# A change to a kernel

A Trainium2 kernel in Tile for eight cores. Each change is traced through the code before it is run; then its result is given, and at the end why.

## The inputs

From the reference program:

~~~python
kernel_name = 'mk_conv_preact_d2_conv_nchw128_r2_985831'
~~~

The reference program's inputs, by name, type and shape, before any split over the cores:

~~~text
x: bfloat16 [16, 64, 64, 64]
L0_conv_w_in: bfloat16 [128, 64]
L0_conv_b_in: bfloat16 [128]
L0_conv_kg_w1: bfloat16 [128, 128]
L0_conv_kg_b1: bfloat16 [128]
L0_conv_kg_w2: bfloat16 [1152, 128]
L0_conv_kg_b2: bfloat16 [1152]
L0_conv_w_out: bfloat16 [64, 128]
L0_conv_b_out: bfloat16 [64]
L1_conv_w_off: bfloat16 [18, 64, 3, 3]
L1_conv_b_off: bfloat16 [18]
L1_conv_w_mask: bfloat16 [9, 64, 3, 3]
L1_conv_b_mask: bfloat16 [9]
L1_conv_w_def: bfloat16 [64, 64, 3, 3]
L1_conv_w_1x1: bfloat16 [64, 91, 1, 1]
L1_conv_b_1x1: bfloat16 [64]
L1_conv_bn_gamma: bfloat16 [64]
L1_conv_bn_beta: bfloat16 [64]
L1_conv_bn_mean: bfloat16 [64]
L1_conv_bn_var: bfloat16 [64]
~~~

## The kernel

This version passes the check below.

~~~python
import contextlib
import numpy as np
import ml_dtypes
import concourse.bass as bass
import concourse.tile as tile
from concourse import mybir
BF = mybir.dt.bfloat16
F32 = mybir.dt.float32
U16 = mybir.dt.uint16
ACT = mybir.ActivationFunctionType
OP = mybir.AluOpType
RNG = 5
MAGIC = 12582912.0
PX = 4096
RING = 6
def input_shard_spec():
    return {"x": (("core_a", "core_b", "hbm"), None, None, None)}
def _first_group(a, ti):
    return (2 * a + ti - 1 - RNG) // 6
def _groups(a, ti):
    lo, hi = 2 * a + ti - 1 - RNG, 2 * a + ti + RNG
    g0 = _first_group(a, ti)
    return [(n, g0 + n) for n in range(3) if 0 <= g0 + n <= 10 and 6 * (g0 + n) <= hi and 6 * (g0 + n) + 5 >= lo]
def _last_group(qd):
    qd = min(qd, 7)
    return max(g for i in range(4) for ti in range(3) for _, g in _groups(4 * qd + i, ti))
def _consts():
    p = np.arange(128)
    bf = ml_dtypes.bfloat16
    ident = np.eye(128)
    sa = np.zeros((32, 128))
    sb = np.zeros((32, 128))
    for lane in range(128):
        b, r, q = lane // 64, lane // 32 % 2, lane % 32
        base = 12 * b + 6 * r
        for hl in range(2):
            sa[base + hl, lane] = 2.0 * (1 + q)
            sb[base + hl, lane] = 2.0 * (1 - q)
            w = 2 if q else 4
            sa[base + w + hl, lane] = -2.0
            sb[base + w + hl, lane] = 2.0
    sa = np.tile(sa, (4, 1))
    sb = np.tile(sb, (4, 1))
    wpk = np.zeros((128, 32))
    for i in range(128):
        wpk[i, (127 - i) // 4] = 16.0 ** ((127 - i) % 4)
    perm = np.zeros((128, 27))
    for t in range(9):
        perm[2 * t, t] = 0.5
        perm[2 * t + 1, 9 + t] = 1.0
        perm[18 + t, 18 + t] = 1.0
    cor = np.zeros((128, 256))
    for t in range(9):
        oob = np.zeros((64, 64))
        for y in range(64):
            for x in range(64):
                oob[y, x] = not (0 <= y + t // 3 - 1 < 64 and 0 <= x + t % 3 - 1 < 64)
        c = np.zeros(256)
        cc = oob[:, [0, 63]].copy()
        cc[0] = 0
        cc[63] = 0
        c[0:128] = -cc.reshape(-1)
        c[128:192] = -oob[0]
        c[192:256] = -oob[63]
        cor[t] = cor[64 + t] = c
    cb = np.concatenate([ident, sa, sb, wpk, perm, cor], axis=1).astype(bf)
    pair = np.where((p[:, None] // 2) == (p[None, :] // 2), 0.5, 0.0)
    a = np.arange(32)
    k = np.arange(9)
    yb = (2 * a[None, :, None] + (p[:, None, None] >= 64) + (k // 3)[None, None, :] - 1) * 0.5 - 0.5
    xb = (p[:, None] % 64) + (k % 3)[None, :] - 1.0
    pg = np.zeros((128, 1))
    for c in range(108):
        pg[c] = 8 * 4369.0 * (c // 6 % 2)
    cf = np.concatenate([pair, yb.reshape(128, -1), xb, pg], axis=1).astype(np.float32)
    cn = np.zeros((3, 32, 9))
    for n in range(3):
        for aa in range(32):
            for kk in range(9):
                cn[n, aa, kk] = 3 * (_first_group(aa, kk // 3) + n) - 1
    cn = np.broadcast_to(cn.reshape(1, -1), (128, 864)).astype(bf)
    return cb, cf, np.ascontiguousarray(cn)
def kernel(tc, ins, outs):
    _body(tc, ins, outs, False)
def _body(tc, ins, outs, solo):
    nc = tc.nc
    pe, dve, act, pool, sp = nc.tensor, nc.vector, nc.scalar, nc.gpsimd, nc.sync
    cb_np, cf_np, cn_np = _consts()
    cb_d = nc.inline_tensor(cb_np, name="c_bf")
    cf_d = nc.inline_tensor(cf_np, name="c_f32")
    cn_d = nc.inline_tensor(cn_np, name="c_cn")
    far_d = nc.dram_tensor("far_tags_scratch", [8, 2, 108, 128], U16)
    tags_d = nc.dram_tensor("tags_scratch", [8, 2, 108, 128], U16)
    pid = None if solo else {e.engine: e.partition_id() for e in (pool, sp)}
    of = outs[0][:, :, :, :].rearrange("b c h w -> (b c) (h w)")
    gat = None if solo else [nc.dram_tensor(f"gathered{q}", [128, 8, 512], BF) for q in range(8)]
    es = contextlib.ExitStack()
    with tc.manual_schedule(engines={mybir.EngineType.PE, mybir.EngineType.Activation, mybir.EngineType.DVE}), es:
        cst = es.enter_context(tc.sbuf_pool(name="cst", bufs=1))
        X1 = cst.tile([128, PX], F32, name="X1")
        G1S = cst.tile([128, 66, 64], BF, name="G1S")
        CB = cst.tile([128, cb_np.shape[1]], BF, name="CB")
        CF = cst.tile([128, cf_np.shape[1]], F32, name="CF")
        CN = cst.tile([128, 3, 288], BF, name="CN")
        ident = CB[:, 0:128]
        SA = CB[:, 128:256]
        SB = CB[:, 256:384]
        WPK = CB[:, 384:416]
        PERM = CB[0:27, 416:443]
        COR = CB[:, 443:699]
        PAIR = CF[:, 0:128]
        YB = CF[:, 128:416].rearrange("p (a k) -> p a k", a=32)
        XB = CF[:, 416:425]
        PG = CF[0:108, 425:426]
        ONE = cst.tile([128, 1], F32, name="ONE")
        NRNG = cst.tile([128, 1], F32, name="NRNG")
        warm_act = cst.tile([128, 1], F32, name="warm_act")
        WD = cst.tile([128, 2, 576], BF, name="WD")
        WOM = cst.tile([128, 64], BF, name="WOM")
        B54 = cst.tile([128, 54], F32, name="B54")
        EB = cst.tile([128, 32, 2, 64], BF, name="EB")
        OFF = cst.tile([128, 32, 2, 27], F32, name="OFF")
        M = cst.tile([128, 32, 9, 2], F32, name="M")
        TG = [[cst.tile([128, 27, 4, 32], U16, name=f"TG{b}_{s}") for s in range(2)] for b in range(2)]
        RTs = [cst.tile([128, 8, 3, 128], BF, name=f"RT{s}") for s in range(2)]
        ZB = [cst.tile([128, 2, 4, 576], BF, name=f"Z{s}") for s in range(RING)]
        G02 = [ZB[RING - 2 + e][:].rearrange("p b s f -> p (b s f)")[:, 0:4224].rearrange("p (h w) -> p h w", w=64) for e in range(2)]
        with tc.sbuf_pool(name="s1", bufs=1) as s1:
            ps1_cm = tc.psum_pool(name="ps1", bufs=2)
            ps1 = ps1_cm.__enter__()
            def stp(shape, dt, nm):
                return ps1.tile(shape, dt, name=nm, tag="setup")
            X = s1.tile([128, PX], BF, name="X")
            xf = ins["x"][:, :, :, :].rearrange("b c h w -> (b c) (h w)")
            for i in range(4):
                (sp if i % 2 == 0 else act).dma_start(out=X[:, i * 1024:(i + 1) * 1024], in_=xf[:, i * 1024:(i + 1) * 1024])
            sp.dma_start(out=CB[:], in_=cb_d[:, :])
            WI = s1.tile([128, 2, 64], BF, name="WI")
            act.dma_start(out=WI[:, 0, :], in_=ins["L0_conv_w_in"][:, :])
            act.dma_start(out=WI[:, 1, :], in_=ins["L0_conv_w_in"][:, :])
            KW1 = s1.tile([128, 128], BF, name="KW1")
            sp.dma_start(out=KW1[:], in_=ins["L0_conv_kg_w1"][:, :])
            KW2 = s1.tile([128, 9, 128], BF, name="KW2")
            act.dma_start(out=KW2[:], in_=ins["L0_conv_kg_w2"][:, :].rearrange("(c t) h -> c t h", t=9))
            sp.dma_start(out=CF[:], in_=cf_d[:, :])
            cols_b = s1.tile([128, 4], BF, name="cols_b")
            cols = s1.tile([128, 4], F32, name="cols")
            sp.dma_start(out=cols_b[:, 0:1], in_=ins["L0_conv_b_in"][:].unsqueeze(1))
            act.dma_start(out=cols_b[:, 1:2], in_=ins["L0_conv_kg_b1"][:].unsqueeze(1))
            for b in range(2):
                pool.dma_start(out=cols_b[64 * b:64 * b + 64, 2:3], in_=ins["L0_conv_b_out"][:].unsqueeze(1))
            B2 = s1.tile([1, 1152], BF, name="B2")
            sp.dma_start(out=B2[:], in_=ins["L0_conv_kg_b2"][:].unsqueeze(0))
            binr = s1.tile([128, 128], BF, name="binr")
            act.dma_start(out=binr[:], in_=ins["L0_conv_b_in"][:].partition_broadcast(128))
            WOT0 = s1.tile([64, 128], BF, name="WOT0")
            pool.dma_start(out=WOT0[:], in_=ins["L0_conv_w_out"][:, :])
            W27r = s1.tile([27, 576], BF, name="W27r")
            pool.dma_start(out=W27r[0:18, :], in_=ins["L1_conv_w_off"][:, :, :, :].rearrange("k c i j -> k (c i j)"))
            pool.dma_start(out=W27r[18:27, :], in_=ins["L1_conv_w_mask"][:, :, :, :].rearrange("k c i j -> k (c i j)"))
            b27c = s1.tile([27, 1], BF, name="b27c")
            pool.dma_start(out=b27c[0:18, :], in_=ins["L1_conv_b_off"][:].unsqueeze(1))
            pool.dma_start(out=b27c[18:27, :], in_=ins["L1_conv_b_mask"][:].unsqueeze(1))
            W1 = s1.tile([64, 91], BF, name="W1")
            pool.dma_start(out=W1[:], in_=ins["L1_conv_w_1x1"][:, :, :, :].rearrange("o i a b -> o (i a b)"))
            WDF = s1.tile([64, 576], BF, name="WDF")
            pool.dma_start(out=WDF[:], in_=ins["L1_conv_w_def"][:, :, :, :].rearrange("o c i j -> o (c i j)"))
            bnb = s1.tile([64, 5], BF, name="bnb")
            for i, nm in enumerate(["gamma", "beta", "mean", "var"]):
                pool.dma_start(out=bnb[:, i:i + 1], in_=ins["L1_conv_bn_" + nm][:].unsqueeze(1))
            pool.dma_start(out=bnb[:, 4:5], in_=ins["L1_conv_b_1x1"][:].unsqueeze(1))
            pool.dma_start(out=CN[:], in_=cn_d[:, :].rearrange("p (n a) -> p n a", n=3))
            ones = s1.tile([1, 128], BF, name="ones")
            ones9 = s1.tile([128, 1], BF, name="ones9")
            nhalf = s1.tile([128, 1], F32, name="nhalf")
            XP = s1.tile([128, 66, 66], BF, name="XP")
            W27 = s1.tile([128, 9, 54], BF, name="W27")
            W1s = s1.tile([64, 192], BF, name="W1s")
            mxn = s1.tile([128, 2], F32, name="mxn")
            dve.memset(nhalf[:], -0.5)
            dve.memset(ONE[:], 1.0)
            dve.memset(NRNG[:], -RNG / 2)
            dve.memset(ones[:], 1.0)
            dve.memset(ones9[:], 1.0)
            dve.memset(mxn[:], 0.0)
            for e in (0, 65):
                dve.memset(XP[:, e, :], 0.0)
                dve.memset(XP[:, :, e:e + 1], 0.0)
                dve.memset(G1S[:, e, :], 0.0)
                for g in G02:
                    dve.memset(g[:, e, :], 0.0)
            dve.memset(G02[0][:, :, 0:1], 0.0)
            dve.memset(G02[1][:, :, 63:64], 0.0)
            pool.memset(W27[:], 0.0)
            pool.memset(W1s[:], 0.0)
            for b in range(2):
                pool.memset(WD[64 * (1 - b):64 * (1 - b) + 64, b, :], 0.0)
            def warm(n):
                wt = ps1.tile([128, 256], F32, name="warm", tag="wo")
                for _ in range(n):
                    pe.matmul(wt[:], lhsT=ident, rhs=CB[:, 0:256], start=True, stop=True)
            def gn_stats(st, nm):
                mv = s1.tile([128, 2], F32, name=nm + "mv")
                dve.bn_aggr(mv[:], st[:].rearrange("p a b -> p (a b)"))
                dve.scalar_tensor_tensor(mv[:, 1:2], mv[:, 0:1], mv[:, 0:1], mv[:, 1:2], op0=OP.mult, op1=OP.add)
                pp = stp([128, 2], F32, nm + "pp")
                pe.matmul(pp[:], lhsT=PAIR, rhs=mv[:], start=True, stop=True)
                warm(25 if nm == "g1" else 20)
                gm = s1.tile([128, 4], F32, name=nm + "gm")
                dve.tensor_copy(gm[:, 0:2], pp[:])
                dve.scalar_tensor_tensor(gm[:, 2:3], gm[:, 0:1], gm[:, 0:1], gm[:, 1:2], op0=OP.mult, op1=OP.subtract)
                dve.tensor_scalar(gm[:, 2:3], gm[:, 2:3], -1.0, 0.0, op0=OP.mult, op1=OP.max)
                dve.tensor_scalar(gm[:, 2:3], gm[:, 2:3], 1e-5, None, op0=OP.add)
                pool.tensor_tensor(gm[:, 2:3], gm[:, 2:3], nhalf[:], op=OP.pow)
                dve.scalar_tensor_tensor(gm[:, 3:4], gm[:, 0:1], -1.0, gm[:, 2:3], op0=OP.mult, op1=OP.mult)
                return mv, gm
            st1 = s1.tile([128, 8, 6], F32, name="st1")
            for i in range(8):
                dve.bn_stats(st1[:, i, :], X[:, 512 * i:512 * i + 512])
            warm(7)
            w_inT = s1.tile([128, 128], F32, name="w_inT")
            t0 = stp([128, 128], BF, "t0")
            pe.transpose(t0[:], WI[:].rearrange("p a b -> p (a b)"), ident)
            act.copy(w_inT[:], t0[:])
            w1T = s1.tile([128, 128], F32, name="w1T")
            t1 = stp([128, 128], BF, "t1")
            pe.transpose(t1[:], KW1[:], ident)
            act.copy(w1T[:], t1[:])
            w2T = s1.tile([128, 9, 128], BF, name="w2T")
            for h in range(2):
                n = 5 - h
                t3 = stp([128, n, 128], BF, "t3")
                for i in range(n):
                    pe.transpose(t3[:, i, :], KW2[:, 5 * h + i, :], ident)
                act.copy(w2T[:, 5 * h:5 * h + n, :], t3[:])
            warm(4)
            w_outT = s1.tile([128, 64], BF, name="w_outT")
            t2 = stp([128, 64], BF, "t2")
            pe.transpose(t2[:], WOT0[:], ident[0:64, 0:64])
            act.copy(w_outT[:], t2[:])
            pool.tensor_copy(cols[:, 0:3], cols_b[:, 0:3])
            bo2 = cols[:, 2:3]
            mv1, gm1 = gn_stats(st1, "g1")
            for b in range(2):
                h = slice(64 * b, 64 * b + 64)
                dve.tensor_scalar(mxn[h, b:b + 1], mv1[h, 0:1], gm1[h, 2:3], gm1[h, 3:4], op0=OP.mult, op1=OP.add)
            for i in range(4):
                dst = XP[:, 1 + 16 * i:17 + 16 * i, 1:65]
                src = X[:, 1024 * i:1024 * i + 1024].rearrange("p (h w) -> p h w", w=64)
                act.activation(dst, src, ACT.Identity, scale=gm1[:, 2:3], bias=gm1[:, 3:4])
            pl = stp([128, 2], F32, "pl")
            pe.matmul(pl[:], lhsT=w_inT[:], rhs=mxn[:], start=True, stop=True)
            pooled = s1.tile([128, 2], F32, name="pooled")
            dve.tensor_scalar(pooled[:], pl[:], cols[:, 0:1], None, op0=OP.add)
            warm(5)
            hp = stp([128, 2], F32, "hp")
            pe.matmul(hp[:], lhsT=w1T[:], rhs=pooled[:], start=True, stop=True)
            hc = s1.tile([128, 2], F32, name="hc")
            dve.tensor_scalar(hc[:], hp[:], cols[:, 1:2], 0.0, op0=OP.add, op1=OP.max)
            warm(6)
            HB = s1.tile([128, 2, 2, 64], BF, name="HB")
            hcb = hc[:].unsqueeze(2).to_broadcast([128, 2, 64])
            dve.tensor_copy(HB[:, 0], hcb)
            dve.tensor_tensor(HB[:, 1], hcb, HB[:, 0], op=OP.subtract)
            Mt = s1.tile([128, 9, 128], BF, name="Mt")
            KBr = s1.tile([128, 9, 128], BF, name="KBr")
            KB = s1.tile([128, 128], BF, name="KB")
            b2v = B2[:].rearrange("p (c t) -> p t c", t=9)
            kps = []
            for i in range(3):
                kp = ps1.tile([128, 3, 128], F32, name="kp", tag=f"y{i % 2}")
                for hl in range(2):
                    pe.matmul(kp[:], lhsT=HB[:, hl].rearrange("p b c -> p (b c)"), rhs=w2T[:, 3 * i:3 * i + 3, :], start=hl == 0, stop=False)
                pe.matmul(kp[:], lhsT=ones[:], rhs=b2v[:, 3 * i:3 * i + 3, :], start=False, stop=True)
                dve.tensor_tensor(Mt[:, 3 * i:3 * i + 3, :], kp[:], w_inT[:].unsqueeze(1).to_broadcast([128, 3, 128]), op=OP.mult)
                kps.append(kp)
            for i in range(3):
                dve.tensor_tensor(KBr[:, 3 * i:3 * i + 3, :], kps[i][:], binr[:].unsqueeze(1).to_broadcast([128, 3, 128]), op=OP.mult)
            for b in range(2):
                sp.dma_start(out=KB[64 * b:64 * b + 9, :], in_=KBr[64 * b:64 * b + 1, :, :])
            mb = s1.tile([128, 2], F32, name="mb")
            st2 = s1.tile([128, 8, 6], F32, name="st2")
            ysl = {}
            def conv(ch):
                ys = [ps1.tile([128, 8, 64], F32, name=f"y{b}", tag=f"y{b}") for b in range(2)]
                for t in range(9):
                    ti, tj = divmod(t, 3)
                    for b in range(2):
                        pe.matmul(ys[b][:], lhsT=Mt[64 * b:64 * b + 64, t, :],
                                  rhs=XP[64 * b:64 * b + 64, 8 * ch + ti:8 * ch + ti + 8, tj:tj + 64], start=t == 0, stop=False)
                if ch == 0:
                    for b in range(2):
                        mp = stp([128, 1], F32, "mp")
                        pe.matmul(mp[:], lhsT=KB[64 * b:64 * b + 9, :], rhs=ones9[64 * b:64 * b + 9, :], start=True, stop=True)
                        dve.tensor_copy(mb[:, b:b + 1], mp[:])
                for b in range(2):
                    kb, rows = KB[64 * b:64 * b + 9, :], slice(64 * b, 64 * b + 9)
                    for e in range(2):
                        if ch == 7 * e:
                            pe.matmul(ys[b][:, 7 * e, :], lhsT=kb, rhs=COR[rows, 128 + 64 * e:192 + 64 * e], start=False, stop=False)
                    pe.matmul(ys[b][:, :, 0:64:63], lhsT=kb, rhs=COR[rows, 16 * ch:16 * ch + 16], start=False, stop=True)
                hms = []
                for b in range(2):
                    hm = s1.tile([128, 512], BF, name="hm", bufs=4)
                    act.activation(hm[:], ys[b][:].rearrange("p a c -> p (a c)"), ACT.Mish, bias=mb[:, b:b + 1])
                    hms.append(hm)
                ysl[ch] = hms
            def proj(ch):
                op_ = ps1.tile([128, 512], F32, name="wo", tag="wo")
                for b in range(2):
                    pe.matmul(op_[64 * b:64 * b + 64, :], lhsT=w_outT[:], rhs=ysl[ch][b][:], start=True, stop=True)
                xs = X1[:, 512 * ch:512 * ch + 512]
                dve.scalar_tensor_tensor(xs, op_[:], bo2, X[:, 512 * ch:512 * ch + 512], op0=OP.add, op1=OP.add)
                dve.bn_stats(st2[:, ch, :], xs)
            bn = s1.tile([64, 8], F32, name="bn")
            W1aT = s1.tile([64, 64], BF, name="W1aT")
            bcol = s1.tile([64, 128], BF, name="bcol")
            ebs = s1.tile([128, 64], BF, name="ebs")
            wdv = WDF[:].rearrange("o (c t) -> o t c", t=9)
            def wprep0():
                pool.tensor_copy(bn[:, 0:5], bnb[:])
                pool.tensor_scalar(bn[:, 5:6], bn[:, 3:4], 1e-5, None, op0=OP.add)
                pool.tensor_tensor(bn[:, 5:6], bn[:, 5:6], nhalf[0:64, :], op=OP.pow)
                pool.tensor_tensor(bn[:, 5:6], bn[:, 5:6], bn[:, 0:1], op=OP.mult)
                pool.tensor_tensor(bn[:, 6:7], bn[:, 4:5], bn[:, 2:3], op=OP.subtract)
                pool.tensor_tensor(bn[:, 6:7], bn[:, 6:7], bn[:, 5:6], op=OP.mult)
                pool.tensor_tensor(bn[:, 6:7], bn[:, 6:7], bn[:, 1:2], op=OP.add)
                pool.tensor_tensor(bn[:, 7:8], bn[:, 5:6], bn[:, 5:6], op=OP.add)
                pool.tensor_copy(bcol[:], bn[:, 6:7].to_broadcast([64, 128]))
                bbc = s1.tile([27, 128], BF, name="bbc")
                pool.tensor_copy(bbc[:], b27c[:].to_broadcast([27, 128]))
                w27p = stp([128, 9, 27], F32, "w27p")
                w27v = W27r[:].rearrange("o (c t) -> o t c", t=9)
                for b in range(2):
                    for t in range(9):
                        pe.matmul(w27p[64 * b:64 * b + 64, t, :], lhsT=w27v[:, t, :], rhs=PERM, start=True, stop=True)
                b54p = stp([128, 27], F32, "b54p")
                pe.matmul(b54p[:], lhsT=bbc[:], rhs=PERM, start=True, stop=True)
                for b in range(2):
                    act.copy(W27[64 * b:64 * b + 64, :, 27 * b:27 * b + 27], w27p[64 * b:64 * b + 64])
                    act.copy(B54[:, 27 * b:27 * b + 27], b54p[:])
                act.activation(W1s[:, 0:64], W1[:, 0:64], ACT.Copy, scale=bn[:, 5:6])
                act.activation(W1s[:, 160:169], W1[:, 64:82:2], ACT.Copy, scale=bn[:, 7:8])
                act.activation(W1s[:, 169:178], W1[:, 65:82:2], ACT.Copy, scale=bn[:, 5:6])
                act.activation(W1s[:, 178:187], W1[:, 82:91], ACT.Copy, scale=bn[:, 5:6])
            def wprep1():
                t5 = stp([128, 2, 64], BF, "t5")
                pe.transpose(t5[0:64, 0, :], W1s[:, 0:64], ident[0:64, 0:64])
                pe.transpose(t5[:, 1, :], W1s[:, 64:192], ident[0:64, 0:64])
                act.copy(W1aT[:], t5[0:64, 0, :])
                act.copy(WOM[:], t5[:, 1, :])
                ebp = stp([128, 64], F32, "ebp")
                pe.matmul(ebp[:], lhsT=bcol[:], rhs=ident[0:64, 0:64], start=True, stop=True)
                act.copy(ebs[:], ebp[:])
                pool.tensor_copy(EB[:].rearrange("p a b o -> p (a b) o"), ebs[:].unsqueeze(1).to_broadcast([128, 64, 64]))
            def wprep2():
                for k0, k1 in ((0, 5), (5, 9)):
                    wp = stp([128, k1 - k0, 64], F32, "wp")
                    for k in range(k0, k1):
                        for b in range(2):
                            pe.matmul(wp[64 * b:64 * b + 64, k - k0, :], lhsT=wdv[:, k, :], rhs=W1aT[:], start=True, stop=True)
                    for b in range(2):
                        h = slice(64 * b, 64 * b + 64)
                        act.copy(WD[h, b, 64 * k0:64 * k1], wp[h].rearrange("p k o -> p (k o)"))
            def zeros():
                for s in range(RING - 2):
                    pool.memset(ZB[s][:, :, 0, :], 0.0)
                for s in range(2):
                    pool.memset(RTs[s][:], 0.0)
                    for b in range(2):
                        pool.memset(TG[b][s][64 * (1 - b):64 * (1 - b) + 64], 0)
            fillers = {1: [zeros], 2: [wprep0], 4: [wprep1], 5: [wprep2]}
            conv(0)
            for ch in range(8):
                if ch < 7:
                    conv(ch + 1)
                for u in fillers.get(ch, []):
                    u()
                proj(ch)
            warm(18)
            _, gm2 = gn_stats(st2, "g2")
            ps1_cm.__exit__(None, None, None)
            ps_o = es.enter_context(tc.psum_pool(name="ps_o", bufs=2, reuse_waits="tile"))
            ps_m = es.enter_context(tc.psum_pool(name="ps_m", bufs=4, reuse_waits="tile"))
            ps_b = es.enter_context(tc.psum_pool(name="ps_b", bufs=2, reuse_waits="tile"))
            cuts = [0, 17, 33, 49, 64]
            sc, bi = gm2[:, 2:3], gm2[:, 3:4]
            x1v = X1[:].rearrange("p (h w) -> p h w", w=64)
            def apply(i):
                src, r = x1v[:, cuts[i]:cuts[i + 1]], slice(1 + cuts[i], 1 + cuts[i + 1])
                act.activation(G1S[:, r, :], src, ACT.Identity, scale=sc, bias=bi)
                dve.tensor_scalar(G02[0][:, r, 1:64], src[:, :, 0:63], sc, bi, op0=OP.mult, op1=OP.add)
                (pool if i >= 1 else dve).tensor_scalar(G02[1][:, r, 0:63], src[:, :, 1:64], sc, bi, op0=OP.mult, op1=OP.add)
            shifted = [G02[0], G1S[:], G02[1]]
            opts = {}
            def off_mm(c):
                opts[c] = opt = (ps_b if c < 2 else ps_o).tile([128, 8, 54], F32, name="opt", tag="pb" if c < 2 else "O")
                for i in range(8):
                    a = 8 * c + i
                    for t in range(9):
                        ti, tj = divmod(t, 3)
                        pe.matmul(opt[:, i, :], lhsT=shifted[tj][:, 2 * a + ti:2 * a + ti + 2, :],
                                  rhs=W27[:, t, :], start=t == 0, stop=t == 8)
            def off_evac(c):
                oc = OFF[:, 8 * c:8 * c + 8]
                dve.tensor_tensor(oc.rearrange("p a b k -> p a (b k)"), opts[c][:], B54[:].unsqueeze(1).to_broadcast([128, 8, 54]), op=OP.add)
            def off_mask(c):
                oc = OFF[:, 8 * c:8 * c + 8]
                act.activation(M[:, 8 * c:8 * c + 8], oc[:, :, :, 18:27].rearrange("p a b k -> p a k b"), ACT.Sigmoid)
            evac_n = [0]
            early = [True]
            def evac(out, in_):
                evac_n[0] += 1
                if not early[0] and evac_n[0] % 3 == 0:
                    dve.tensor_copy(out, in_)
                else:
                    act.copy(out, in_)
            def zgen_units(g, slot=None):
                zb = ZB[g % RING if slot is None else slot]
                def unit(sl, h, b):
                    def run():
                        j = 3 * g + sl
                        zp = ps_m.tile([128, 288], F32, name="zp", tag="m")
                        pe.matmul(zp[:], lhsT=G1S[:, 1 + 2 * j:3 + 2 * j, :],
                                  rhs=WD[:, b, 288 * h:288 * h + 288], start=True, stop=True)
                        evac(zb[:, b][:, 1 + sl, 288 * h:288 * h + 288], zp[:])
                    return run
                def zero(sl):
                    def run():
                        for b in range(2):
                            pool.memset(zb[:, b][:, 1 + sl, :], 0.0)
                    return run
                us = []
                for sl in range(3):
                    if 3 * g + sl >= 32:
                        us.append(zero(sl))
                    else:
                        us += [unit(sl, h, b) for h in range(2) for b in range(2)]
                return us
            zs, later = [], []
            for g in range(_last_group(0) + 1):
                for at, u in enumerate(zgen_units(g)):
                    (zs if at % 4 < 2 else later).append(u)
            def zpop(k):
                for u in zs[:k]:
                    u()
                del zs[:k]
            for c in range(4):
                apply(c)
            for c in range(4):
                off_mm(c)
                zpop((0, 4, 6, 3)[c])
        s2 = es.enter_context(tc.sbuf_pool(name="s2", bufs=1, reuse_waits="tile"))
        off_evac(0)
        chunks = [(0, 1), (1, 1), (2, 2), (4, 2), (6, 2)]
        chunk_of = {q: (i, q - q0) for i, (q0, nq) in enumerate(chunks) for q in range(q0, q0 + nq)}
        def prep_units(c, far=None):
            q0, nq = chunks[c] if far is None else (c, 1)
            a0, na = 4 * q0, 4 * nq
            F = 18 * na
            oc = OFF[:, a0:a0 + na]
            mc = M[:, a0:a0 + na].rearrange("p a k b -> p (a k b)")
            RT = RTs[c % 2 if far is None else 1][:, 0:na]
            first = c < 2 or far is not None
            groups = CN[:, :, 9 * a0:9 * a0 + 9 * na] if far is None else far[:]
            td = tags_d if far is None else far_d
            def t_(name, shape, dt=F32):
                return s2.tile([128] + shape, dt, name=name, tag=f"{name}{nq}" if far is None else f"far_{name}", bufs=2 if first and far is None else 1)
            V = {}
            def akb(t):
                return t.rearrange("p (a k b) -> p a k b", a=na, k=9)
            def u_y():
                z, f = t_("z", [F]), t_("f", [F])
                j = t_("j", [2, F], BF)
                dve.tensor_tensor(akb(z[:]), oc[:, :, :, 0:9].rearrange("p a b k -> p a k b"),
                                  YB[:, a0:a0 + na].unsqueeze(3).to_broadcast([128, na, 9, 2]), op=OP.add)
                dve.tensor_scalar(f[:], z[:], MAGIC, MAGIC, op0=OP.add, op1=OP.subtract)
                dve.tensor_tensor(z[:], z[:], f[:], op=OP.subtract)
                dve.scalar_tensor_tensor(j[:, 0], z[:], 0.0, f[:], op0=OP.is_ge, op1=OP.add)
                dve.tensor_copy(j[:, 1], f[:])
                V.update(z=z, j=j)
            def u_w():
                z, VW = V["z"], t_("VW", [F, 2, 3])
                dve.scalar_tensor_tensor(z[:], z[:], -1.0, z[:], op0=OP.mult, op1=OP.max)
                dve.tensor_tensor(VW[:, :, 0, 0], z[:], mc, op=OP.mult)
                dve.scalar_tensor_tensor(VW[:, :, 1, 0], mc, 0.5, VW[:, :, 0, 0], op0=OP.mult, op1=OP.subtract)
                V.update(VW=VW)
            def u_x():
                xc, H4, fx = t_("xc", [F]), t_("H4", [F, 2], BF), t_("fx", [F, 2])
                dve.tensor_tensor(akb(xc[:]), oc[:, :, :, 9:18].rearrange("p a b k -> p a k b"),
                                  XB.unsqueeze(1).unsqueeze(3).to_broadcast([128, na, 9, 2]), op=OP.add)
                for v in range(2):
                    dve.tensor_scalar(H4[:, :, v], xc[:], 32.0 - v, 4.0, op0=OP.is_ge, op1=OP.mult)
                V.update(fx=fx, H4=H4, xc=xc)
            def u_vw():
                VW, fx = V["VW"], V["fx"]
                dve.scalar_tensor_tensor(fx[:], V["H4"][:], -8.0, V["xc"][:].unsqueeze(2).to_broadcast([128, F, 2]), op0=OP.mult, op1=OP.add)
                dve.tensor_tensor(VW[:, :, :, 1:3], VW[:, :, :, 0:1].to_broadcast([128, F, 2, 2]),
                                  fx[:].unsqueeze(2).to_broadcast([128, F, 2, 2]), op=OP.mult)
            def rt(hl):
                return RT.rearrange("p a j (g q) -> p (a j) g q", g=4)[:, :, 0:3, hl:24:2]
            def vwv():
                return V["VW"][:].rearrange("p (a j g b) r i -> p (a j) g (b r i)", a=na, j=3, g=3, b=2)
            def u_hi():
                act.copy(rt(0), vwv())
            def u_om():
                act.copy(RT[:, :, 0:2, 96:114], oc[:, :, :, 0:18])
                act.copy(RT[:, :, 0:2, 114:123], M[:, a0:a0 + na].rearrange("p a k b -> p a b k"))
            def u_lo():
                (dve if first else pool).tensor_tensor(rt(1), vwv(), rt(0), op=OP.subtract)
            def u_t1():
                t1 = t_("t1", [2, 3, 9 * na, 2], BF)
                for r in range(2):
                    (dve if first else pool).tensor_tensor(
                        t1[:, r], V["j"][:, r].rearrange("p (ak b) -> p ak b", b=2).unsqueeze(1).to_broadcast([128, 3, 9 * na, 2]),
                        groups.unsqueeze(3).to_broadcast([128, 3, 9 * na, 2]), op=OP.subtract)
                V.update(t1=t1)
            def u_t2():
                t1, t2 = V["t1"], t_("t2", [2, 3, 9 * na, 2], BF)
                f1 = t1[:].rearrange("p r n c b -> p (r n c b)")
                dve.tensor_scalar(f1, f1, 0.0, None, op0=OP.max)
                dve.scalar_tensor_tensor(t2[:].rearrange("p r n c b -> p (r n c b)"), f1, 3.0, f1, op0=OP.is_le, op1=OP.mult)
                V.update(t2=t2, T=t_("T", [2, 9 * na, 2, 2, 3], BF))
            def u_T(r, v):
                def run():
                    eng = pool if (r, v) in (((0, 0),) if first else ((0, 0), (0, 1), (1, 0))) else dve
                    eng.tensor_tensor(V["T"][:, :, :, r, v, :].rearrange("p b c n -> p c b n"),
                                      V["t2"][:, r].rearrange("p n c b -> p c b n"),
                                      V["H4"][:, :, v].rearrange("p (c b) -> p c b", b=2).unsqueeze(3).to_broadcast([128, 9 * na, 2, 3]), op=OP.add)
                return run
            def u_tag():
                tp = ps_m.tile([108, 2, na, 32], F32, name="tp", tag="m")
                T = V["T"][:].rearrange("p b (a k) r v n -> p b a (k r v n)", k=9)
                for b in range(2):
                    for i in range(na):
                        pe.matmul(tp[:, b, i, :], lhsT=T[:, b, i], rhs=WPK, start=True, stop=True)
                tgs = s2.tile([108, 2, nq, 128], U16, name="tgs", tag=f"tgs{nq}" if far is None else "far_tgs", bufs=2 if far is None else 1)
                act.activation(tgs[:].rearrange("p b q e -> p (b q e)"), tp[:].rearrange("p b a e -> p (b a e)"), ACT.Identity, bias=PG)
                for b in range(2):
                    sp.dma_start(out=td[q0:q0 + nq, b].rearrange("q p e -> p q e"), in_=tgs[:, b])
            Ts = [u_T(r, v) for r in range(2) for v in range(2)]
            return [u_y, u_x, u_t1, u_t2] + Ts + [u_w, u_vw, u_hi, u_om, u_lo, u_tag]
        Rt = {}
        def tag_loads(qd, far=False):
            slot, td = (1, far_d) if far else (qd % 2, tags_d)
            for x0, x1, v in ((1, 32, 0), (0, 1, 1)):
                for b in range(2):
                    tg = TG[b][slot]
                    for r in range(2):
                        src = td[qd, b].rearrange("(k r v n) e -> r v k (n e)", k=9, r=2, v=2)
                        lo = 64 * b + 32 * r
                        sp.dma_start(out=tg[lo + x0:lo + x1].rearrange("p (k n) t e -> p k (n t e)", k=9),
                                     in_=src[r, v].partition_broadcast(x1 - x0))
        def r_units(qd, far=False):
            rt_, at = (RTs[1], 0) if far else (RTs[chunk_of[qd][0] % 2], 4 * chunk_of[qd][1])
            def unit(j):
                def run():
                    if j == 0:
                        Rt[qd] = s2.tile([128, 3, 512], BF, name="R", tag="far_R" if far else "R", bufs=1 if far else 2)
                    rp = ps_m.tile([128, 4, 128], BF, name="rp", tag="m")
                    for i in range(4):
                        pe.transpose(rp[:, i, :], rt_[:, at + i, j, :], ident)
                    evac(Rt[qd][:, j, :], rp[:].rearrange("p a b -> p (a b)"))
                return run
            return [unit(j) for j in range(3)]
        Ot, Ss, pas, pbs = {}, {}, {}, {}
        def init_o(qd):
            Ot[qd] = O = ps_o.tile([128, 4, 2, 64], F32, name="O", tag="O")
            pe.matmul(O[:], lhsT=ident, rhs=EB[:, 4 * qd:4 * qd + 4], start=True, stop=False)
            for b in range(2):
                for i in range(4):
                    pe.matmul(O[:, i, b, :], lhsT=Rt[qd][96:128, b, 128 * i:128 * i + 128], rhs=WOM[96:128, :], start=False, stop=False)
        steps = [(qd, k) for qd in range(8) for k in range(9)]
        def do_pa(s):
            qd, k = steps[s]
            j, g = divmod(k, 3)
            pas[s] = ps_m.tile([128, 512], F32, name="pa", tag="m")
            pe.matmul(pas[s][:], lhsT=SA[32 * g:32 * g + 32, :], rhs=Rt[qd][32 * g:32 * g + 32, j, :], start=True, stop=True)
        def do_pb(s):
            qd, k = steps[s]
            j, g = divmod(k, 3)
            pbs[s] = ps_b.tile([128, 512], F32, name="pb", tag="pb")
            pe.matmul(pbs[s][:], lhsT=SB[32 * g:32 * g + 32, :], rhs=Rt[qd][32 * g:32 * g + 32, j, :], start=True, stop=True)
        def pair_ab(s):
            for i in range(s, s + 2):
                do_pa(i)
            for i in range(s, s + 2):
                do_pb(i)
            for i in range(s, s + 2):
                do_s(i)
        def do_s(s):
            sa_ = s2.tile([128, 512], BF, name="sa_", tag="sa_", bufs=3)
            S = s2.tile([128, 512], BF, name="S", tag="S", bufs=6)
            act.activation(sa_[:], pas.pop(s)[:], ACT.Relu)
            dve.scalar_tensor_tensor(S[:], pbs.pop(s)[:], 0.0, sa_[:], op0=OP.max, op1=OP.min)
            Ss[s] = S
        def sparse(s, i0, i1):
            qd, k = steps[s]
            S, O = Ss[s], Ot[qd]
            for i in range(i0, i1):
                gl = _groups(4 * qd + i, k // 3)
                for b in range(2):
                    for gi, (n, gg) in enumerate(gl):
                        last = k == 8 and i == 3 and b == 1 and gi == len(gl) - 1
                        pe.matmul_sparse(O[:, i, b, :], lhsT=S[:, 128 * i:128 * i + 128], tags=TG[b][qd % 2][:, 3 * k + n, i, :],
                                         rhs=ZB[gg % RING][:, b][:, :, 64 * k:64 * k + 64], start=False, stop=last)
        def far_flag():
            big = s2.tile([128, 32, 2, 9], BF, name="big")
            hit = s2.tile([128, 2], F32, name="hit")
            dy = OFF[:, :, :, 0:9]
            for e, sign in enumerate((1.0, -1.0)):
                act.activation(big[:], dy, ACT.Relu, scale=sign, bias=NRNG[:], accum_out=hit[:, e:e + 1])
            cnt = ps_m.tile([1, 1], F32, name="cnt", tag="m")
            for e in range(2):
                pe.matmul(cnt[:], lhsT=hit[:, e:e + 1], rhs=ONE[:], start=e == 0, stop=e == 1)
            flag = s2.tile([1, 1], F32, name="flag")
            act.copy(flag[:], cnt[:])
            return flag[:].bitcast(mybir.dt.int32)
        def far_pass(kept):
            far = s2.tile([128, 3, 36], BF, name="far")
            for sl in range(3):
                pool.memset(ZB[3 + sl][:, :, 0, :], 0.0)
            for m in range(4):
                for n in range(3):
                    dve.memset(far[:, n, :], float(3 * (3 * m + n) - 1))
                    if 3 * m + n <= 10:
                        for u in zgen_units(3 * m + n, 3 + n):
                            u()
                for qd in range(8):
                    us = prep_units(qd, far)
                    for u in us:
                        u()
                    tag_loads(qd, True)
                    for u in r_units(qd, True):
                        u()
                    O = ps_o.tile([128, 4, 2, 64], F32, name="O", tag="O")
                    eb = EB[:, 4 * qd:4 * qd + 4]
                    todo = [(k, i, b, n) for k in range(9) for i in range(4) for b in range(2) for n in range(3)
                            if 3 * m + n <= 10 and 3 * m + n not in [g for _, g in _groups(4 * qd + i, k // 3)]]
                    pe.matmul(O[:], lhsT=ident, rhs=eb, start=True, stop=not todo)
                    for k in range(9):
                        if any(t[0] == k for t in todo):
                            do_pa(9 * qd + k)
                            do_pb(9 * qd + k)
                            do_s(9 * qd + k)
                        for t in todo:
                            if t[0] == k:
                                _, i, b, n = t
                                pe.matmul_sparse(O[:, i, b, :], lhsT=Ss[9 * qd + k][:, 128 * i:128 * i + 128], tags=TG[b][1][:, 3 * k + n, i, :],
                                                 rhs=ZB[3 + n][:, b][:, :, 64 * k:64 * k + 64], start=False, stop=t == todo[-1])
                    act.copy(eb, O[:])
            Rt.clear()
            Rt.update(kept)
        SOt = {}
        def send(cc, qd, oq):
            if solo:
                sp.dma_start(out=of[0:128, 512 * qd:512 * qd + 512], in_=oq[:])
            else:
                cc.remote_dma_broadcast_einops(gat[qd][:, :, :], oq[:], remote_sem=cc.sems[qd], repeat="R p f -> S p R f")
        def fetch(cc, qds, eng):
            if not solo:
                for q in qds:
                    cc.wait_inc(cc.sems[q], 16, acquire=[gat[q][:, :, :]])
                for arm in tc.Switch({eng.engine: pid[eng.engine]}, 8):
                    if arm == 0:
                        for q in qds:
                            eng.dma_start(out=of[:, 512 * q:512 * q + 512].rearrange("(r p) f -> p r f", p=128), in_=gat[q][:, :, :])
        def finish_units(cc, qd):
            def u1():
                SO = s2.tile([128, 4, 128], BF, name="SO", tag="SO", bufs=2)
                act.activation(SO[:].rearrange("p a b -> p (a b)"), Ot.pop(qd)[:].rearrange("p a b o -> p (a b o)"), ACT.Silu)
                SOt[qd] = SO
            def u2():
                fp = ps_m.tile([128, 4, 128], BF, name="fp", tag="m")
                for i in range(4):
                    pe.transpose(fp[:, i, :], SOt[qd][:, i, :], ident)
                sl = slice(512 * qd, 512 * qd + 512)
                oq = s2.tile([128, 512], BF, name="oq", tag="oq", bufs=4)
                dve.tensor_tensor(oq[:], fp[:].rearrange("p a b -> p (a b)"), X1[:, sl], op=OP.add)
                send(cc, qd, oq)
            return [u1, u2]
        def main(cc):
            main_(cc)
        def main_(cc):
            zdone = _last_group(0) + 1
            p0, p1 = prep_units(0), prep_units(1)
            def run(us):
                for u in us:
                    u()
            run(p0[:8])
            off_mask(0)
            off_evac(1)
            off_mask(1)
            p0[-1]()
            tag_loads(0)
            run(p0[8:10])
            off_evac(2)
            off_evac(3)
            run(p0[10:12])
            flag = far_flag()
            run(p0[12:-1])
            zpop(3)
            run(r_units(0))
            off_mask(2)
            off_mask(3)
            act.activation(warm_act[:], ONE[:], ACT.Silu)
            run(p1[:8])
            with tc.If(nc.values_load(flag) == 0, preferred_fallthrough_block=False) as near:
                pass
            with near.Else():
                far_pass(dict(Rt))
            early[0] = False
            init_o(0)
            pair_ab(0)
            zpop(6)
            pair_ab(2)
            zpop(100)
            n = len(steps)
            zq = later
            pend = {s: [] for s in range(n + 1)}
            side = {s: [] for s in range(n + 1)}
            def sp_put(table, qd, slots, units):
                for at, u in zip(slots, units):
                    table[9 * qd + at].append(u)
            sp_put(side, 0, (0, 0, 0, 1, 1), p1[8:-1])
            sp_put(pend, 0, (0,), p1[-1:])
            for c, q, slots in ((2, 0, (3, 4, 5, 6, 7, 7, 7, 7, 7, 8, 8, 9, 9, 10)),
                                (3, 1, (2, 3, 4, 5, 6, 6, 6, 6, 10, 11, 12, 13, 14, 10)),
                                (4, 3, (2, 3, 4, 5, 6, 6, 6, 6, 10, 11, 12, 13, 14, 10))):
                us = prep_units(c)
                sp_put(side, q, slots[:-1], us[:-1])
                sp_put(pend, q, slots[-1:], us[-1:])
            for qd in range(8):
                if qd < 7:
                    sp_put(pend, qd, (2, 3, 4), r_units(qd + 1))
                    sp_put(side, qd, (2,), [lambda q=qd + 1: tag_loads(q)])
                if qd > 0:
                    f1, f2 = finish_units(cc, qd - 1)
                    sp_put(side, qd, (0,), [f1])
                    sp_put(pend, qd, (int(qd < 7),), [f2])
                if qd == 4:
                    sp_put(side, qd, (6,), [lambda: fetch(cc, (0, 1, 2), pool)])
            zlast = 10
            for s in range(n):
                qd, k = steps[s]
                if k == 0:
                    while zdone <= zlast and zdone - RING < (8 * qd - 6) // 6 and zdone <= _last_group(qd + 1 + min(qd, 1)):
                        zq += zgen_units(zdone)
                        zdone += 1
                if s == 1:
                    for r in range(RING - 2, RING):
                        pool.memset(ZB[r][:, :, 0, :], 0.0)
                for _ in range(1 + (qd == 0)):
                    if zq:
                        zq.pop(0)()
                if s % 2 == 0 and s + 2 < n:
                    for i in range(s + 2, s + 4):
                        if steps[i][1] == 0:
                            init_o(steps[i][0])
                    if s + 4 < n:
                        pair_ab(s + 4)
                for u in side[s]:
                    u()
                sparse(s, 0, 2)
                for _ in range(1 + (qd == 0)):
                    if zq:
                        zq.pop(0)()
                for u in pend[s]:
                    u()
                sparse(s, 2, 4)
            for u in finish_units(cc, 7):
                u()
            fetch(cc, (3, 4, 5, 6, 7), sp)
        if solo:
            main(None)
        else:
            with tc.collective(replica_groups=[list(range(8))], shared_outs=[g[:, :, :] for g in gat], sems=8) as cc:
                main(cc)
~~~

## The check

Each version is built for the chip and then run in the instruction-level simulator with its race detector on. The run must end, and the outputs must be finite and agree with the reference within bounds. A version can fail by a data race, a semaphore race, a deadlock, NaN or inf, wrong values, a read of memory that it has not written, or a refusal by the build. The simulator fills memory that was never written with NaN and refuses most reads of bytes that still belong to an earlier tile. Tile gives a tile its slot at its first write; tiles of one tag take their slots in the order in which the code first writes them, while other ready work may be reordered; a deadlock over slots is found when the kernel is built.

## Change 1, to the kernel above

~~~diff
--- before.py
+++ after.py
@@ -411,7 +411,7 @@
             early = [True]
             def evac(out, in_):
                 evac_n[0] += 1
-                if not early[0] and evac_n[0] % 3 == 0:
+                if not early[0] and evac_n[0] % (3 if evac_n[0] > 80 else 6) == 0:
                     dve.tensor_copy(out, in_)
                 else:
                     act.copy(out, in_)
@@ -724,8 +724,8 @@
                     table[9 * qd + at].append(u)
             sp_put(side, 0, (0, 0, 0, 1, 1), p1[8:-1])
             sp_put(pend, 0, (0,), p1[-1:])
-            for c, q, slots in ((2, 0, (3, 4, 5, 6, 7, 7, 7, 7, 7, 8, 8, 9, 9, 10)),
-                                (3, 1, (2, 3, 4, 5, 6, 6, 6, 6, 10, 11, 12, 13, 14, 10)),
+            for c, q, slots in ((2, 0, (2, 3, 8, 11, 13, 13, 13, 13, 4, 5, 6, 7, 7, 16)),
+                                (3, 1, (8, 9, 10, 11, 12, 12, 12, 12, 13, 14, 15, 16, 16, 17)),
                                 (4, 3, (2, 3, 4, 5, 6, 6, 6, 6, 10, 11, 12, 13, 14, 10))):
                 us = prep_units(c)
                 sp_put(side, q, slots[:-1], us[:-1])
@@ -733,7 +733,7 @@
             for qd in range(8):
                 if qd < 7:
                     sp_put(pend, qd, (2, 3, 4), r_units(qd + 1))
-                    sp_put(side, qd, (2,), [lambda q=qd + 1: tag_loads(q)])
+                    sp_put(side, qd, (8 if qd == 1 else 2,), [lambda q=qd + 1: tag_loads(q)])
                 if qd > 0:
                     f1, f2 = finish_units(cc, qd - 1)
                     sp_put(side, qd, (0,), [f1])
~~~

### Trace

1. Hunk 1 alters `evac`: the modulus becomes 6 until `evac_n[0]` exceeds 80, then 3. It touches the DVE/ACT choice for copies of `zp` and `rp` out of PSUM tag "m". Hunk 2 alters slots for `prep_units(2)` and `prep_units(3)`: s2 tags ending in "2", `RTs[0]`, `RTs[1]`, `tgs2`, `tags_d`. Hunk 3 moves `tag_loads(2)` from at=2 to at=8 in quad 1: `TG[b][0]`.

2. Hunk 1: which values of `evac_n` meet the new modulus? `early[0] = False` follows `far_pass(dict(Rt))`, whose Else body is always traced. It calls `zgen_units` for groups 0 to 10: 32 slices of 4 units give 128 calls, and 8 quads of 3 `r_units` give 24. The counter is past 152 before `early[0]` is cleared, so the modulus is always 3 where it is used. The hunk picks no different engine at all.

3. Unit order is y, x, t1, t2, T×4, w, vw, hi, om, lo, tag. For c=2 (base 0) the new steps are y 2, x 3, w 4, vw 5, hi 6, om 7, lo 7, t1 8, t2 11, T 13, tag in pend 16. Is anything read through `V` before it is set? `u_w` needs z (step 2). `u_vw` needs VW (4), H4, xc and fx (3). `u_t1` needs j (2). `u_T` needs t2 and T from 11 and H4 from 3. `u_tag` needs T from 13. `u_w` overwrites z in place, but j was taken inside `u_y`. Each producer comes first, including the pairs om/lo, which share step 7 after hi at 6.

4. c=3 (base 9): y 17, x 18, t1 19, t2 20, T 21, w 22, vw 23, hi 24, om 25, lo 25, tag in pend 26. This is the natural order with w before vw; the largest index, 26, lies inside tables of 73 entries.

5. Tags such as `z2`, `j2`, `T2` have one buffer. Could chunk 3 write one while chunk 2 still needs it? Chunk 2's last uses are z at 4, VW at 7, j at 8, t1 at 11, H4 and t2 at 13, T at pend 16. Chunk 3 starts at 17, and its T is first written at 21. Chunk 4 keeps base 27, y at 29, after chunk 3's tag at 26. No lifetimes cross, so no in-order engine waits for a release it must itself issue later.

6. `RTs[0]`: chunk 2 writes at 6 and 7, after `r_units(0)`, which ran before the loop. `r_units(2)` transposes at pend 11, 12, 13 and `r_units(3)` at 20 to 22; chunk 4 writes hi at 39. `RTs[1]`: chunk 1 is read at pend 2 to 4, chunk 3 writes at 24 and 25, and `r_units(4)` reads at 29 to 31. For Rt, `pair_ab(18)` runs at s=14 and `init_o(2)` at s=16, both after pend 13.

7. Does `tag_loads(2)` precede its tags? `u_tag` for quads 2 and 3 is now in pend 16, so the old at=2 (s=11) would have been too early; hunk 3 puts the load at 9+8=17. Side 17 follows pend 16, so the DRAM write is traced before the read and Tile gets a read-after-write edge, the same adjacency as 10 and 11 before. `tag_loads(3)` is at s=20. `tag_loads(4)` is at 29 against 26, and `tag_loads(6)` at 47 against chunk 4's tag at 37. `tag_loads(1)` stays at side 2.

8. `TG[b][0]`: quad 0's sparse matmuls end at s=8, the load is at 17, and quad 2's first read is `sparse(18, 0, 2)`. That read may stall PE while the DMA lands. The DMA chain is PE `tp` matmuls at 16, ACT `tgs`, SP store, SP load; none needs a PE instruction after 17, so no cycle arises.

9. PSUM tag "m" has 4 buffers. `tp` is [108, 2, 8, 32] fp32, 2048 bytes, one bank, consumed at once by ACT. Its PE matmuls at 16 wait for Pool and DVE T work of s=13. Pool there needs t2 (DVE, 11) and H4 (DVE, 18 steps ahead of nothing later), so the T work depends only on earlier instructions.

10. Correction to step 9's wording: H4 comes from `u_x` at s=3. The Pool `u_lo` at 7 needs ACT `u_hi` at 6, also earlier. Pool's `fetch` at s=42 is unmoved.

11. No operand shape or engine changes, and space is unchanged. The riskiest new access is the load of quad 2's tags; `(8 if qd == 1 else 2,)` puts it one step after the store. No fault was found, so the forecast is a pass.

Verdict before the run: it passes the check (chance of passing: 94 in 100).

### Result

The version passed the check.

## Why change 1 passed

A near version deadlocked:

~~~text
concourse.bass_interp.DeadlockException: Deadlock detected!
Tile H4_11789 (needed by I-11792, InstTensorScalarPtr from kernel.py::493) is waiting for a slot of tag 'H42' of pool 's2' (bufs=1); all of that tag's slots are held by H4_11396.
If the tiles on a line above must be live at the same time, raise bufs= for their tag or give some of them another tag.
Core 0, ins I-11793, InstTensorScalarPtr from kernel.py::493 deadlocked waiting for instruction I-11792, InstTensorScalarPtr from kernel.py::493 to start in instruction I-11793
[cut]
~~~

From that version to this one:

~~~diff
--- before.py
+++ after.py
@@ -726,5 +726,5 @@
             sp_put(pend, 0, (0,), p1[-1:])
             for c, q, slots in ((2, 0, (2, 3, 8, 11, 13, 13, 13, 13, 4, 5, 6, 7, 7, 16)),
-                                (3, 1, (2, 3, 4, 5, 6, 6, 6, 6, 10, 11, 12, 13, 14, 10)),
+                                (3, 1, (8, 9, 10, 11, 12, 12, 12, 12, 13, 14, 15, 16, 16, 17)),
                                 (4, 3, (2, 3, 4, 5, 6, 6, 6, 6, 10, 11, 12, 13, 14, 10))):
                 us = prep_units(c)
~~~

Moving chunk 2's tag work later stretches the life of `H4`. For chunks of two quads its tag is `H42` in pool `s2`, and `bufs=2 if first and far is None else 1` gives it one slot. With slots `(2, 3, 8, 11, 13, 13, 13, 13, ...)`, chunk 2 writes `H4` at step 3 and last reads it in the `u_T` units at step 13.

The near version kept chunk 3 at `(2, 3, 4, ...)` with base 9, so its `u_x` is issued at step 12. That `dve.tensor_scalar(H4[:, :, v], ...)` needs the slot, but its release depends on `u_T` at step 13, and the (1,1) unit of `u_T` stands later on the same in-order, manually scheduled DVE. This matches the message: `H4_11789` waits for a slot "held by H4_11396". The stall was found in the build, so nothing reached a chip.

The line `(3, 1, (8, 9, 10, 11, 12, ...` issues chunk 3's `u_x` at step 18, after step 13. Its first write of `T` moves from 15 to 21, after chunk 2's tag unit at 16. In the kernel before the change, chunk 2's `u_T` was at step 7, its last `H4` reader `u_vw` at 8, and chunk 3's `u_x` at 12. The rule comes from the code and the message: where both stand on one in-order engine, a single-slot tile's last reader must be issued before the next tile's first write.

The trace in hindsight. The forecast was right. Step 5 decided it: it sets chunk 2's last `H4` read at 13 against chunk 3's start at 17, the order whose absence stopped the near version.

Step 2 is false in "24 for `r_units`": the call stands inside `for m in range(4)` and `for qd in range(8)`, so 4 × 8 × 3 = 96. With 128 slice calls `far_pass` makes 224 `evac` calls, not 152. Its conclusion stands, since the count exceeds 80 before `early[0] = False`.

Step 9's "18 steps ahead of nothing later" is false: `H4` is written at step 3, ten before `u_T`; step 10 corrects it.

The result settles the deadlock doubts of steps 5, 8 and 9 for the build and the simulator.

To carry over. When a change delays the last reader of a tile whose tag has one slot, list the next tile's first write under that tag and check that it is issued after that reader, above all where both stand on one in-order engine.
